# A change to a kernel

A Trainium2 kernel in Tile. Each change is traced through the code before it is run; then its result is given, and at the end why.

## The inputs

From the reference program:

~~~python
kernel_name = 'mk_conv_seq_d2_conv_nchw1024_0b55bf'
~~~

The reference program's inputs, by name, type and shape:

~~~text
x: float32 [4, 1024, 56, 56]
L0_conv_w1: float32 [256, 1024, 1, 1]
L0_conv_b1: float32 [256]
L0_conv_w_off: float32 [18, 256, 3, 3]
L0_conv_b_off: float32 [18]
L0_conv_w2: float32 [256, 256, 3, 3]
L0_conv_b2: float32 [256]
L0_conv_w3: float32 [1024, 256, 1, 1]
L0_conv_b3: float32 [1024]
L1_conv_w1: float32 [256, 1024, 1, 1]
L1_conv_b1: float32 [256]
L1_conv_g1: float32 [256]
L1_conv_be1: float32 [256]
L1_conv_w2: float32 [256, 256, 3, 3]
L1_conv_b2: float32 [256]
L1_conv_g2: float32 [256]
L1_conv_be2: float32 [256]
L1_conv_w3: float32 [1024, 256, 1, 1]
L1_conv_b3: float32 [1024]
L1_conv_g3: float32 [1024]
L1_conv_be3: float32 [1024]
L1_conv_residual_scale: float32 [1]
~~~

## The kernel

This version passes the check below. Parts that the changes do not touch are left out, as marked.

~~~python
from contextlib import ExitStack
import concourse.bass as bass
import concourse.tile as tile
from concourse import mybir
from concourse.masks import make_identity
from concourse._compat import with_exitstack
F32 = mybir.dt.float32
I32 = mybir.dt.int32
AF = mybir.ActivationFunctionType
ALU = mybir.AluOpType
N, CIN, H, W = 4, 1024, 56, 56
CB = 256
KC = CIN // 128
KB = CB // 128
HW = H * W
ROWS = 8
BLK = ROWS * W
NJ = H // ROWS
NB = N * NJ
PW = W + 2
TAPS = 9
OFFS = 2 * TAPS
QUADS = H // 4 // 2
HALF = 4 * QUADS
PIECE = QUADS * W
SEQ = (1, 2, 3, 4, 0, 5)
TARGET = (0, 0, 1, 2, 3, 3)
WIN = (2, 4, 5)
EARLY = (2, 4)
SIZES = (512, 512, 512, 512, 384, 384, 320)
STARTS = [sum(SIZES[:j]) for j in range(NJ)]
NTILES = (HW + 127) // 128
NT = 4
R2S = 5
# ... lines 35 to 44 left out
for _n, _k in (("a_b1", KB), ("a_b2", KB), ("a_b3", KC),
               ("b1", KB), ("g1", KB), ("be1", KB),
# ... lines 47 to 52 left out
def deform_bottleneck_then_bn_bottleneck(
# ... lines 54 to 64 left out
    chan: bass.AP,
    res_scale: bass.AP,
    out: bass.AP,
):
    nc = tc.nc
    const = ctx.enter_context(tc.tile_pool(name="const", bufs=1))
    dram = ctx.enter_context(tc.tile_pool(name="dram", bufs=1, space=bass.MemoryType.DRAM))
    x_v = x.rearrange("n (k p) h w -> n p k (h w)", p=128)
    out_v = out.rearrange("n (k p) h w -> n p k (h w)", p=128)
    x1_d = dram.tile([N, CIN, HW], F32, tag="x1_d", name="x1_d")
    x1_v = x1_d.rearrange("n (k p) q -> n p k q", p=128)
    u0_d = dram.tile([128, KB * 3 * CB], F32, tag="u0_d", name="u0_d")
    y1_d = dram.tile([N, CB, HW], F32, tag="y1_d", name="y1_d")
    y1_v = y1_d.rearrange("n (k p) q -> n p k q", p=128)
    tables = [
        dram.tile([TROWS, 2, CB], F32, tag=f"table{n}", name=f"table{n}") for n in range(N)
    ]
# ... lines 82 to 88 stand in the diff
    def cols(name, k):
        c = COLS[name]
# ... lines 91 to 98 stand in the diff
            nc.vector.bn_aggr(mv[:, i, :], stats[:, i])
        return scale_shift_of(mv[:, :, 0], mv[:, :, 1], k, g, be, name)
    def scale_shift_of(mean, var, k, g, be, name, bias=None):
        sc = const.tile([128, k], F32, tag=f"sc_{name}", name=f"sc_{name}")
        sh = const.tile([128, k], F32, tag=f"sh_{name}", name=f"sh_{name}")
        nc.scalar.activation(sc, var, AF.Sqrt, bias=eps_t)
        nc.vector.reciprocal(sc, sc)
        nc.vector.tensor_mul(sc, sc, g)
        if bias is None:
            nc.vector.tensor_mul(sh, mean, sc)
            nc.vector.tensor_sub(sh, be, sh)
        else:
            nc.vector.tensor_add(sh, mean, bias)
            nc.vector.tensor_sub(sh, bias, sh)
            nc.vector.tensor_mul(sh, sh, sc)
# ... lines 114 to 120 stand in the diff
    m_t = const.tile([128, 1], F32, tag="m_t", name="m_t")
    sp = const.tile([128, 1], F32, tag="sp", name="sp")
    nc.vector.tensor_scalar_mul(e_t, s_t, -1.0)
    nc.vector.tensor_tensor(e_t, e_t, s_t, ALU.min)
    nc.scalar.activation(e_t, e_t, AF.Exp)
    nc.vector.tensor_scalar_add(u_t, e_t, 1.0)
# ... lines 127 to 135 left out
    nc.vector.tensor_scalar_max(sp, s_t, 0.0)
# ... lines 137 to 139 left out
    us = {}
    with ExitStack() as l0:
        wp = l0.enter_context(tc.tile_pool(name="w_l0", bufs=1))
        l0a = ExitStack()
        wa = l0a.enter_context(tc.tile_pool(name="w_l0a", bufs=1, side="right"))
        xin = l0a.enter_context(tc.tile_pool(name="xin", bufs=4, side="right"))
        worka = l0a.enter_context(tc.tile_pool(name="work_a", bufs=1, side="right"))
        xres = l0.enter_context(tc.tile_pool(name="xres", bufs=5))
        gat = l0.enter_context(tc.tile_pool(name="gat", bufs=8))
        work = l0.enter_context(tc.tile_pool(name="work", bufs=2))
        w3p = l0.enter_context(tc.tile_pool(name="work3", bufs=3))
        positions = l0.enter_context(tc.tile_pool(name="positions", bufs=1))
# ... lines 152 to 157 stand in the diff
        boff = wp.tile([128, 2 * TAPS], F32, tag="boff", name="boff")
        w2 = wp.tile([128, 7, TAPS, 128], F32, tag="w2", name="w2")
        w3 = wp.tile([128, KB, CIN], F32, tag="w3", name="w3")
        c1w = wp.tile([128, KC, CB], F32, tag="c1w", name="c1w")
        def load_later():
            w2_v = a_w2.rearrange("(h p) t (o m) -> o h p t m", p=128, m=128)
# ... lines 164 to 172 left out
        pos = wp.tile([128, NTILES, TAPS, 2], F32, tag="pos", name="pos")
        pix_i = wp.tile([128, NTILES], I32, tag="pix_i", name="pix_i")
        nc.gpsimd.iota(pix_i, pattern=[[128, NTILES]], base=0, channel_multiplier=1)
        pix = wp.tile([128, NTILES], F32, tag="pix", name="pix")
        nc.vector.tensor_copy(pix, pix_i)
        row = wp.tile([128, NTILES, 2], F32, tag="row", name="row")
        late = wp.tile([128, NTILES], F32, tag="late", name="late")
        nc.vector.tensor_scalar(late, pix, 0.5, 1.0 / W, op0=ALU.add, op1=ALU.mult)
# ... lines 181 to 184 left out
        nc.vector.scalar_tensor_tensor(
            row[:, :, 1], row[:, :, 0], -float(W), pix, ALU.mult, ALU.add
        )
        for k in range(TAPS):
            for d, step in ((0, k // 3 - 1), (1, k % 3 - 1)):
                nc.vector.tensor_scalar(
                    pos[:, :, k, d], row[:, :, d], float(step), None, op0=ALU.add
                )
        def load_zeros():
            zero = w3p.tile([128, CB], F32, tag="s", name="zero", bufs=8)
            nc.vector.memset(zero[: PW + 2], 0.0)
            for n in range(N):
# ... lines 197 to 206 left out
        xts = {}
        def load_x(n, j, kk):
            if n == N:
                return
            if (n, j) == (0, 0):
                nc.sync.dma_start(w1[:, kk : kk + 2], w1_v[:, kk : kk + 2])
# ... lines 213 to 218 stand in the diff
            xts[n, j, kk] = xt
        zero_col = wp.tile([128, 1], F32, tag="zero_col", name="zero_col")
        nc.vector.memset(zero_col, 0.0)
        def begin_with(z, bias):
            nc.scalar.activation(
                z, zero_col.to_broadcast([128, z.shape[1]]), AF.Identity, bias=bias
            )
        BEGUN, LAST = "begun", "last"
        def run(jobs):
            next(jobs[0])
            yield BEGUN
            next(jobs[1])
            for i, job in enumerate(jobs):
                if i == len(jobs) - 1:
                    yield LAST
                yield from job
                if i + 2 < len(jobs):
                    next(jobs[i + 2])
        for i in range(2):
            z = psz.tile([128, 512], F32, tag="z", name=f"z_{i}")
            for c in range(4):
                nc.tensor.matmul(
                    z[:, c * 128 : (c + 1) * 128], ident, ident, start=(c == 0), stop=True,
                    skip_group_check=True,
                )
        def stage_a(n, j):
            b = n * NJ + j
            f = feat
            def clip(h, acc, bias):
                nc.scalar.activation(
                    f[:, h, :, 1 : 1 + W],
                    acc.rearrange("p (r w) -> p r w", w=W),
# ... lines 251 to 262 left out
            following = (n, j + 1) if j + 1 < NJ else (n + 1, 0)
            if n == 0:
                sums = [
                    pst.tile([128, 512], F32, tag=f"tap{2 * (j % 2) + h}", name=f"acc1_{b}_{h}")[
                        :, :BLK
                    ]
                    for h in range(KB)
                ]
# ... lines 271 to 278 stand in the diff
            else:
                def channels(h):
                    z = psz.tile([128, 512], F32, tag="z", name=f"acc1_{b}_{h}")[:, :BLK]
                    begin_with(z, col("a_b1", h))
                    yield
# ... lines 284 to 290 stand in the diff
                yield from run([channels(h) for h in range(KB)])
            if j > 1:
                yield from stage_b(n, j - 2)
            yield None
            ft = worka.tile([128, QFULL + 1, CB], F32, tag="ft", name=f"ft_{b}")
            for half in range(2):
                tp = ps1.tile([128, 2, CB], F32, tag="bank", name=f"ftp_{b}_{half}")
                for i in range(2):
                    t = 2 * half + i
                    m = 128 if t < QFULL else QREST
                    for h in range(KB):
                        fv = f[:, h].rearrange("p r w -> p (r w)")
                        nc.tensor.transpose(
                            tp[:m, i, h * 128 : (h + 1) * 128],
                            fv[:, t * 128 : t * 128 + m],
                            ident,
                        )
                yield CB
                if half == 0:
                    nc.scalar.copy(ft[:, 0:2, :], tp)
                else:
                    nc.scalar.copy(ft[:, 2, :], tp[:, 0, :])
                    nc.scalar.copy(ft[:QREST, 3, :], tp[:QREST, 1, :])
            q = PW * (ROWS * j + 1)
            for corner, s in enumerate((0, PW)):
                r = q - s + TPAD
                nc.sync.dma_start(
                    tables[n][r : r + QFULL * 128, corner, :].rearrange("(t p) c -> p t c", p=128),
                    ft[:, :QFULL, :],
                )
# ... lines 321 to 326 stand in the diff
                    nc.tensor.matmul(
                        pm[64 * h : 64 * h + 64, :],
                        woff[:, h, kj, :],
                        f[:, h, :, kj : kj + W],
                        start=(kj == 0),
                        stop=(kj == 2),
                    )
            yield 3 * BLK
            part = worka.tile([128, BLK], F32, tag="part", name=f"part_{b}")
            nc.scalar.copy(part, pm)
            for ki in range(3):
                y0, y1 = ROWS * j + 1 - ki, ROWS * (j + 1) + 1 - ki
                lo, hi = max(y0, 0), min(y1, H)
                for h in range(KB):
                    to = (3 * h + ki) * OFFS
                    at = 64 * h + ki * OFFS
                    nc.sync.dma_start(
                        offc[to : to + OFFS, lo * W : hi * W],
                        part[at : at + OFFS, (lo - y0) * W : (hi - y0) * W],
                    )
        def stage_b(n, j):
            t0 = STARTS[j] // 128
            nt = (SIZES[j] + 127) // 128
            wts[n, j] = positions.tile([128, 4, nt, TAPS], F32, tag=f"wts{j}", name=f"wts_{n}_{j}")
            idxs[n, j] = positions.tile([128, nt, TAPS], I32, tag=f"idxs{j}", name=f"idxs_{n}_{j}")
# ... lines 352 to 354 left out
            for t in range(nt):
                nc.tensor.transpose(
                    po[:, t],
                    offc[:, (t0 + t) * 128 : (t0 + t + 1) * 128],
                    ident[:rows, :rows],
                )
            yield nt * 128
            shape = [128, NT, TAPS, 2]
            o = work.tile(shape, F32, tag="o", name=f"o_{n}_{j}", bufs=1)[:, :nt]
            oi = work.tile(shape, I32, tag="oi", name=f"oi_{n}_{j}", bufs=1)[:, :nt]
            fl = work.tile(shape, F32, tag="fl", name=f"fl_{n}_{j}", bufs=1)[:, :nt]
            hi = work.tile(shape, F32, tag="hi", name=f"hi_{n}_{j}", bufs=1)[:, :nt]
            lo = work.tile(shape, F32, tag="lo", name=f"lo_{n}_{j}", bufs=1)[:, :nt]
            off = worka.tile([128, BLK], F32, tag="part", name=f"off_{n}_{j}")
# ... lines 369 to 377 left out
            nc.vector.tensor_scalar(o, o, -1.0, float(H), op0=ALU.max, op1=ALU.min)
            nc.vector.tensor_copy(oi, o)
            nc.vector.tensor_scalar(fl, oi, float(H - 1), None, op0=ALU.min)
# ... lines 381 to 387 left out
            nc.vector.scalar_tensor_tensor(
                o[:, :, :, 0], fl[:, :, :, 0], float(PW), fl[:, :, :, 1], ALU.mult, ALU.add
            )
            nc.vector.tensor_scalar(
                idxs[n, j], o[:, :, :, 0], float(PW + 1 + TPAD), None, op0=ALU.add
            )
        taps = [(n, j, k) for n in range(N) for j in range(NJ) for k in range(TAPS)]
        samples, turned, accs, r2s = {}, {}, {}, {}
        def sample(n, j, k):
            size = SIZES[j]
            for t in range((size + 127) // 128):
                m = min(128, size - t * 128)
                g = gat.tile([128, 4 * CB], F32, tag="g", name=f"g_{n}_{j}_{k}_{t}")
# ... lines 401 to 408 left out
                s = w3p.tile([128, CB], F32, tag="s", name=f"s_{n}_{j}_{k}_{t}", bufs=8)
                wt = wts[n, j][:m, :, t, k : k + 1]
                nc.scalar.activation(s[:m], g[:m, 0:CB], AF.Copy, scale=wt[:, 0])
                for corner in range(1, 4):
                    nc.vector.scalar_tensor_tensor(
                        s[:m],
                        g[:m, corner * CB : (corner + 1) * CB],
# ... lines 416 to 421 left out
        def turn(n, j, k):
            size = SIZES[j]
            half = size // 2
            sts = w3p.tile([128, 7, 256], F32, tag="sts", name=f"sts_{n}_{j}_{k}", bufs=2)
# ... lines 426 to 429 left out
            for t in range((size + 127) // 128):
                m = min(128, size - t * 128)
                s = samples.pop((n, j, k, t))
                for h in range(KB):
                    nc.tensor.transpose(
                        banks[h][:, t * 128 : t * 128 + m],
                        s[:m, h * 128 : (h + 1) * 128],
                        ident[:m, :m],
                    )
            for h, to in ((0, sts[:, 0:3:2, :half]), (1, sts[:, 3:5, :half])):
                nc.scalar.copy(to, banks[h][:, :size].rearrange("p (e q) -> p e q", e=2))
# ... lines 441 to 446 left out
        def tap(n, j, k):
            size = SIZES[j]
            half = size // 2
# ... lines 450 to 456 left out
            for i, (a, b) in enumerate(PRODUCTS):
                nc.tensor.matmul(
# ... lines 459 to 462 left out
                    stop=(k == TAPS - 1),
                    skip_group_check=True,
                )
            if k == TAPS - 1:
                r2 = work.tile([128, KB, 512], F32, tag="r2", name=f"r2_{n}_{j}", bufs=R2S)
                p3, p5, p4 = (
                    w3p.tile([128, CB], F32, tag="p", name=f"p{i}_{n}_{j}", bufs=3)[:, :half]
                    for i in (3, 5, 4)
                )
                r = [[r2[:, o, e * half : (e + 1) * half] for e in range(2)] for o in range(KB)]
                nc.scalar.copy(r2[:, 0, :size], accs[n, j][0][:, :size])
                nc.scalar.copy(p3, sums[2])
                nc.scalar.copy(p5, sums[3])
                nc.scalar.copy(r2[:, 1, :size], accs[n, j][2][:, :size])
# ... lines 477 to 485 left out
                for o in range(KB):
                    nc.scalar.activation(
                        r2[:, o, :size], r2[:, o, :size], AF.Relu, bias=col("a_b2", o)
                    )
                r2s[n, j] = r2
        def stage_c(n, j):
            b = n * NJ + j
            size = SIZES[j]
            blk = slice(STARTS[j], STARTS[j] + size)
            r2 = r2s.pop((n, j))
            xrs, x1ts, y1s = {}, {}, []
            def load(k):
                if k < KC:
                    xrs[k] = xres.tile([128, 512], F32, tag="xr", name=f"xr_{b}_{k}")[:, :size]
                    nc.sync.dma_start(xrs[k], x_v[n, :, k, blk])
            def wide(k):
                z = psz.tile([128, 512], F32, tag="z", name=f"pr_{b}_{k}")[:, :size]
                nc.scalar.copy(z, xrs[k])
                load(k + 5)
                yield
                for h in range(KB):
                    nc.tensor.matmul(
                        z,
                        w3[:, h, k * 128 : (k + 1) * 128],
                        r2[:, h, :size],
# ... lines 511 to 513 left out
                    )
                yield KB * size
                x1t = w3p.tile([128, 512], F32, tag="x1t", name=f"x1t_{b}_{k}", bufs=X1S)
                x1ts[k] = x1t = x1t[:, :size]
                nc.scalar.activation(x1t, z, AF.Relu, bias=col("a_b3", k))
                nc.sync.dma_start(x1_v[n, :, k, blk], x1t)
# ... lines 520 to 528 stand in the diff
                yield
                for i in range(KC // 2):
                    k = part * KC // 2 + i
                    nc.tensor.matmul(
                        z,
                        c1w[:, k, h * 128 : (h + 1) * 128],
                        x1ts[k],
                        start=False,
                        stop=(i == KC // 2 - 1),
                        skip_group_check=True,
# ... lines 539 to 547 stand in the diff
                + [first(h, 0) for h in range(KB)]
                + [wide(k) for k in range(KC // 2 + 1, KC)]
                + [first(h, 1) for h in range(KB)]
            )
# ... lines 552 to 557 stand in the diff
        def filters():
            pool = l1.enter_context(tc.tile_pool(name="filters", bufs=1, side="right"))
            many = KB * (HALF + 2) * W
            ends = pool.tile([128, many], F32, tag="rows", name="ends")
            each = KB * 3 * CB
            w_0, w_2 = ends[:, :each], ends[:, each : 2 * each]
            for p in range(1, 5):
                u[p] = pool.tile([128, KB, 3, CB], F32, tag=f"u{p}", name=f"u{p}")
# ... lines 566 to 569 left out
            yield
            stt = nc.vector.scalar_tensor_tensor
            nc.vector.tensor_add(u1, w_0, w_2)
            yield
            nc.vector.tensor_sub(u2, u3, u1)
            yield
            nc.vector.tensor_add(u1, u3, u1)
            yield
            nc.vector.tensor_scalar_mul(u2, u2, 1.0 / 6)
            nc.vector.tensor_scalar_mul(u1, u1, -1.0 / 6)
            yield
            stt(u4, w_2, 4.0, w_0, ALU.mult, ALU.add)
            yield
            stt(u3, u3, 2.0, u4, ALU.mult, ALU.add)
            yield
            stt(u4, u4, 2.0, u3, ALU.mult, ALU.subtract)
            yield
            nc.vector.tensor_scalar_mul(u3, u3, 1.0 / 24)
            nc.vector.tensor_scalar_mul(u4, u4, 1.0 / 24)
            yield
            nc.vector.tensor_scalar_mul(w_0, w_0, 0.25)
            nc.sync.dma_start(u0_d, w_0)
            yield
            flat = pool.tile([128, many], F32, tag="rows", name="rows")
            first_rows.append(flat.rearrange("p (h r w) -> p h r w", h=KB, w=W))
            raw_rows(first_rows[0][:, :, : HALF + 1], 0, 0)
            yield
# ... lines 597 to 602 stand in the diff
            yield
            nc.vector.tensor_add(w_1, w_1, us[p])
            nc.vector.tensor_scalar_mul(w_1, w_1, 0.5)
            yield
            nc.vector.tensor_sub(us[p], us[p], w_1)
            yield
        def raw_rows(to, n, half):
            lo = HALF * half
            for h in range(KB):
                nc.sync.dma_start(
                    to[:, h].rearrange("p r w -> p (r w)"),
                    y1_v[n, :, h, lo * W : (lo + HALF + 1 - half) * W],
                )
        for kk in range(0, KC, 2):
            load_x(0, 0, kk)
        woff_in = worka.tile([128, QFULL + 1, CB], F32, tag="ft", name="woff_in")
# ... lines 619 to 628 left out
        for kk in range(0, KC, 2):
            load_x(0, 1, kk)
        nc.sync.dma_start(boff, a_boff.to_broadcast([128, 2 * TAPS]))
        nc.vector.tensor_tensor(
            pos.rearrange("p t k d -> p t (k d)"),
            pos.rearrange("p t k d -> p t (k d)"),
            boff.rearrange("p (o c) -> p o c", o=1).to_broadcast([128, NTILES, 2 * TAPS]),
            ALU.add,
        )
        for j in range(NJ):
# ... lines 639 to 644 left out
        first_ones = [(n, j) for n in range(1, N) for j in range(NJ)]
        last_ones = []
        share = (
            len(first_ones) * (KB * KC * BLK + 3 * BLK + 2 * CB + NT * 128)
            + (N * HW - SIZES[-1]) * 2 * KB * KC
        ) / (N * HW * TAPS)
        running = []
        def due(n, j, k):
            if n + 1 == N or (j, k) != (NJ - 1, TAPS - 3):
                return False
            return (first_ones and first_ones[0][0] == n + 1) or {stage, upcoming} & set(running)
        def next_stage(n, j, passed):
            if first_ones and first_ones[0][0] == n + 1 and first_ones[0][1] <= j + 1:
                if first_ones[0][1] <= passed * (NJ + 1) or not last_ones:
                    running.append(stage_a(*first_ones.pop(0)))
                    return running[-1]
            if last_ones:
                return stage_c(*last_ones.pop(0))
            return None
        for _ in last_positions(0):
            pass
        ahead = iter(taps)
# ... lines 667 to 673 stand in the diff
            nxt = next(ahead, None)
# ... lines 675 to 688 stand in the diff
            while budget > 0 or due(n, j, k):
                if stage is None:
                    stage = waiting or upcoming
                    if stage is None:
                        stage = next_stage(n, j, passed)
                        if stage is None:
                            break
                    elif stage is upcoming:
                        upcoming = None
                cost = next(stage, 0)
                if cost == LAST:
                    upcoming = next_stage(n, j, passed)
                    if upcoming is not None:
                        next(upcoming)
                elif cost == 0:
                    if stage is waiting:
                        waiting = None
                    stage = None
                elif cost in (None, BEGUN):
                    if not due(n, j, k):
# ... lines 709 to 723 stand in the diff
        psq = l1.enter_context(tc.tile_pool(name="psq", bufs=4, space=bass.MemoryType.PSUM))
        psb = l1.enter_context(tc.tile_pool(name="psb", bufs=4, space=bass.MemoryType.PSUM))
        wino = l1.enter_context(tc.tile_pool(name="wino", bufs=1))
        stt = nc.vector.scalar_tensor_tensor
        v, vs = [], []
        for p in range(6):
# ... lines 730 to 732 left out
            v.append(t)
            width = W if p in WIN else PW // 2
            vs.append(wino.tile([128, QUADS, KB, width], F32, tag=f"vs{p}", name=f"vs{p}"))
        u[0] = wino.tile([128, KB, 3, CB], F32, tag="u0", name="u0")
        nc.sync.dma_start(u[0], u0_d.rearrange("p (h j o) -> p h j o", h=KB, j=3))
        u[5] = wino.tile([128, KB, 3, CB], F32, tag="u5", name="u5")
        nc.sync.dma_start(u[5], b_w2.rearrange("(h p) (i j) o -> i p h j o", p=128, j=3)[2])
        for p in range(6):
            if p not in us:
                us[p] = wino.tile([128, KB, CB], F32, tag=f"us{p}", name=f"us{p}")
        sum_t = wino.tile([128, KB, QUADS, W], F32, tag="sum_t", name="sum_t")
        far_t = wino.tile([128, KB, QUADS, W], F32, tag="far_t", name="far_t")
        parts = [(n, half) for n in range(N) for half in range(2)]
        def by_rows(flat):
            return flat.rearrange("p (r h w) -> p r h w", h=KB, w=W)
        rows_t = first_rows[0]
        size = (HALF + 2) * KB * W
        first_d = by_rows(y2[N - 2].rearrange("p h q -> p (h q)")[:, :size])
        next_d = by_rows(rows_t.rearrange("p h r w -> p (h r w)"))
        edge = wino.tile([128, KB, W], F32, tag="edge", name="edge")
        def load(i):
            n, half = parts[i]
            d = next_d if i else first_d
            pieces = []
            if i == 0:
                for h in range(KB):
                    pieces.append((d[:, 1:, h, :], rows_t[:, h, : HALF + 1, :], h))
            else:
                lo = HALF * half
                land = y2[N - 1].rearrange("p h (r w) -> p h r w", w=W)[
                    :, :, lo : lo + HALF + 1 - half
                ]
                if half:
                    nc.sync.dma_start(edge, y1_v[n, :, :, (lo - 1) * W : lo * W])
                raw_rows(land, n, half)
                for h in range(KB):
                    if half:
                        pieces.append((d[:, 0, h, :], edge[:, h], h))
                    pieces.append((d[:, 1 : 1 + HALF + 1 - half, h, :], land[:, h], h))
            nc.gpsimd.memset(d[:, HALF + 1 if half else 0], 0.0)
            for to, of, h in pieces:
                for e in range(2):
                    c = slice(e * (W // 2), (e + 1) * (W // 2))
                    nc.scalar.activation(
                        to[..., c],
                        of[..., 1 - e : W : 2],
                        AF.Relu,
                        bias=sh1[:, h : h + 1],
                        scale=sc1[:, h : h + 1],
                    )
            return d
        def inputs(i, d, ps):
            half_c = PW // 2
            for p in ps:
                if p in WIN and i:
                    nc.gpsimd.memset(v[p][:, :, :, 0:1], 0.0)
            for hs in [slice(h, h + 1) for h in range(KB)] if i == 0 else [slice(0, KB)]:
                def row(r):
                    return d[:, r : r + 4 * (QUADS - 1) + 1 : 4, hs, :]
                def of(p):
                    return v[p][:, :, hs, 1 : 1 + W]
                if len(ps) == 2:
                    p, q = ps
                    x = of(q)
# ... lines 797 to 803 left out
                    stt(of(p), y, float(p + 1) / 2, x, ALU.mult, ALU.add)
                    stt(of(q), y, -float(p + 1) / 2, x, ALU.mult, ALU.add)
                else:
                    (p,) = ps
                    r = 0 if p == 0 else 1
                    stt(of(p), row(r + 2), -5.0, row(r + 4), ALU.mult, ALU.add)
                    stt(of(p), row(r), 4.0, of(p), ALU.mult, ALU.add)
                for p in ps:
                    if p in WIN:
                        x0, x1 = v[p][:, :, hs, 1:half_c], v[p][:, :, hs, half_c : 2 * half_c - 1]
                        nc.vector.tensor_add(vs[p][:, :, hs, : W // 2], x1, x0)
                        nc.vector.tensor_sub(vs[p][:, :, hs, W // 2 :], x0, x1)
                        x = v[p][:, :, hs].rearrange("p r h (e c) -> p r h e c", e=2)
                        to, nxt = x[..., : half_c - 1], x[..., 1:]
                        nc.vector.tensor_sub(to, nxt, to)
# ... lines 819 to 823 left out
        half_w = W // 2
        def rows_of(n, half, r):
            t = y2[n].rearrange("p o (r w) -> p o r w", w=W)
            r0 = HALF * half + r
            return t[:, :, r0 : r0 + 4 * (QUADS - 1) + 1 : 4, :]
        def halves(i, p):
            n, half = parts[i]
            to = rows_of(n, half, TARGET[p])
            return to[:, :, :, 0:W:2], to[:, :, :, 1:W:2]
# ... lines 833 to 835 left out
        def products(ps, terms, first=False, last=False, alone=False):
            for o in range(KB):
                of = slice(o * 128, (o + 1) * 128)
                pairs = [(wt[:, h, of], x[:, :, h]) for h in range(KB) for wt, x in terms]
                for j, (wt, x) in enumerate(pairs):
                    nc.tensor.matmul(
# ... lines 842 to 844 left out
                        start=first and j == 0 and (alone or o == 0),
# ... lines 846 to 848 left out
        def begin(i, p):
            even, odd = halves(i, p)
            q = bank(psq, "q", i, p, half_w)
            if p in WIN:
                products(q, [(us[p], vs[p][..., half_w:])], first=True)
                nc.scalar.activation(odd, q, AF.Copy, scale=-2.0)
                return q
            x0, x1 = v[p][..., : PW // 2], v[p][..., PW // 2 :]
            products(
                q,
                [(u[p][:, :, c], x1[..., c // 2 : c // 2 + half_w]) for c in (0, 2)],
                first=True,
            )
            b = bank(psb, "b", i, p, half_w + 1)
            products(b, [(u[p][:, :, 1], x0)], first=True, last=True, alone=True)
            for o in [slice(o, o + 1) for o in range(KB)] if p == 1 else [slice(0, KB)]:
                bias = col("b2", o.start) if p == 1 else 0.0
                nc.scalar.activation(odd[:, o], q[:, o], AF.Identity, bias=bias)
                nc.scalar.activation(
                    even[:, o], b[:, o, :, :half_w], AF.Identity, bias=bias, scale=-1.0
                )
            nc.vector.tensor_add(odd, odd, b[..., 1:])
            return q
        def middle(i, p, q):
            if p in WIN:
                even, _ = halves(i, p)
                products(q, [(u[p][:, :, 1], vs[p][..., :half_w])])
                nc.scalar.copy(even, q)
# ... lines 877 to 882 stand in the diff
                b = bank(psb, "b", i, p, half_w)
                products(b, [(u[p][:, :, 0], x0)], first=True, last=True, alone=True)
                nc.vector.tensor_add(odd, odd, q)
                nc.vector.tensor_sub(even, even, b)
            else:
                products(
                    q,
                    [(us[p], vs[p][..., :half_w]), (u[p][:, :, 2], vs[p][..., 1 : 1 + half_w])],
                    last=True,
# ... lines 892 to 902 stand in the diff
            elif p == 4:
                nc.vector.tensor_add(far_t, r[2], r[3])
                nc.vector.tensor_sub(r[3], r[2], r[3])
                for o in range(KB):
                    stt(r[2][:, o], far_t[:, o], 4.0, sum_t[:, o], ALU.mult, ALU.add)
                nc.vector.tensor_add(sum_t, sum_t, far_t)
# ... lines 909 to 919 stand in the diff
        ENDS = (0, len(parts) - 1)
        between = len(parts) - 2
        CUTS = 2
        moved = wino.tile([128, 2, KB, between * CUTS], F32, tag="moved", name="moved")
        mv_0 = wino.tile([128, KB, 2], F32, tag="mv_0", name="mv_0")
        away = wino.tile([128, KB], F32, tag="away", name="away")
        passed = wino.tile([128, HALF * W // CUTS], F32, tag="passed", name="passed")
        in_sum = wino.tile([128, 2, KB], F32, tag="in_sum", name="in_sum")
        def reference():
            for o in range(KB):
                nc.vector.bn_aggr(mv_0[:, o, :], y2_stats[:, o, 3 : 3 + 4 * 6])
            nc.vector.tensor_scalar_mul(away, mv_0[:, :, 0], -1.0)
        def passes(i):
            n, half = parts[i]
            size = HALF * W // CUTS
            for o in range(KB):
                for c in range(CUTS):
                    at = half * HALF * W + c * size
                    k = (i - 1) * CUTS + c
                    for f, func in enumerate((AF.Identity, AF.Square)):
                        nc.scalar.activation(
                            passed,
                            y2[n][:, o, at : at + size],
# ... lines 943 to 946 left out
                        yield
        def gather():
            count = float(between * HALF * W)
            whole = y2_stats[:, :, 0:3]
            nc.vector.tensor_reduce(in_sum, moved, mybir.AxisListType.X, ALU.add)
            nc.vector.memset(whole[:, :, 0], count)
            stt(whole[:, :, 1], in_sum[:, 0], 1.0 / count, mv_0[:, :, 0], ALU.mult, ALU.add)
            nc.vector.tensor_mul(in_sum[:, 0], in_sum[:, 0], in_sum[:, 0])
            stt(
                whole[:, :, 2], in_sum[:, 0], -1.0 / count, in_sum[:, 1], ALU.mult, ALU.add
            )
        ds = {0: load(0)}
# ... lines 959 to 967 stand in the diff
        for i, p in [(i, p) for i in range(len(parts)) for p in SEQ] + [(len(parts), None)]:
            begun = begin(i, p) if p is not None else None
            if before is not None:
                j, q, _ = before
                end(*before)
                if j + 1 < len(parts) and q in (2, 4, 0, 5):
                    inputs(j + 1, ds[j + 1], (q - 1, q) if q in (2, 4) else (q,))
                if q == SEQ[-1]:
                    if j == 0:
                        reference()
                    elif j not in ENDS:
# ... lines 979 to 981 left out
                if (j, q) == (len(parts) - 1, SEQ[-2]):
                    gather()
            if p is not None:
                middle(i, p, begun)
            if p == SEQ[0] and i + 1 < len(parts):
                ds[i + 1] = load(i + 1)
            before = (i, p, begun)
    sc2, sh2 = scale_shift(y2_stats, KB, cols("g2", KB), cols("be2", KB), "bn2")
    l3 = ExitStack()
    ps2 = l3.enter_context(tc.tile_pool(name="ps2_l1", bufs=1, space=bass.MemoryType.PSUM))
    ps1 = l3.enter_context(tc.tile_pool(name="ps1_l1", bufs=6, space=bass.MemoryType.PSUM))
    fin = ctx.enter_context(tc.tile_pool(name="fin", bufs=FIN))
    c3w = fin.tile([128, KB, CIN], F32, tag="c3w", name="c3w", bufs=1)
    nc.sync.dma_start(c3w, b_w3.rearrange("(h p) o -> p h o", p=128))
    quarter = c3w.rearrange("p h (r e m) -> p e h r m", e=2, m=128)
    c3s = fin.tile([128, 4, KC // 2, 128], F32, tag="c3s", name="c3s", bufs=1)
# ... lines 998 to 1002 left out
    def wide(n, j, k, name):
        pz = ps1.tile([128, BLK], F32, tag="bank", name=f"{name}_{n}_{j}_{k}")
        for h in range(KB):
            nc.tensor.matmul(
                pz,
                c3w[:, h, k * 128 : (k + 1) * 128],
                y2[n][:, h, j * BLK : (j + 1) * BLK],
# ... lines 1010 to 1013 left out
    stat = ctx.enter_context(tc.tile_pool(name="stat", bufs=1))
    gram = stat.tile([128, KB, KB, 128], F32, tag="gram", name="gram")
    both = stat.tile([128, KB, 2], F32, tag="both", name="both")
    ref, dev = both[:, :, 0], both[:, :, 1]
    ref_all = stat.tile([128, CB], F32, tag="ref_all", name="ref_all")
    ones = stat.tile([128, 1], F32, tag="ones", name="ones")
    nc.vector.memset(ones, 1.0)
    prod = stat.tile([128, KB, CIN], F32, tag="prod", name="prod")
    mom = stat.tile([128, 3, KC], F32, tag="mom", name="mom")
    chunks = [(n, at, min(128, HW - at)) for n in range(N) for at in range(0, HW, 128)]
# ... lines 1024 to 1036 stand in the diff
            nc.gpsimd.memset(yt[:, :, CB : CB + 1], 1.0)
            ms = [m for _, _, m in chunks[i : i + 2]]
            for c in range(2) if min(ms) < 128 else (slice(0, 2),):
                m = ms[c] if isinstance(c, int) else 128
                of = ref_all if isinstance(c, int) else (
                    ref_all.rearrange("p (o c) -> p o c", o=1).to_broadcast([128, 2, CB])
                )
                nc.vector.tensor_tensor(yt[:m, c, :CB], tp[:m, c, :], of[:m], ALU.subtract)
        def moments(i, yt):
            for c, (n, at, m) in enumerate(chunks[i : i + 2]):
                for h in range(KB):
                    nc.tensor.matmul(
                        acc_g[:, h, : CB + 1 - h * 128],
                        yt[:m, c, h * 128 : (h + 1) * 128],
                        yt[:m, c, h * 128 :],
# ... lines 1052 to 1054 left out
        def relu(n, at, to):
            for h in range(KB):
                ys = y2[n][:, h, at:to]
                nc.scalar.activation(
                    ys, ys, AF.Relu, bias=sh2[:, h : h + 1], scale=sc2[:, h : h + 1]
                )
        relu(0, 0, 128)
# ... lines 1062 to 1075 stand in the diff
        for i in range(0, len(chunks), 2):
            n, at, m = chunks[i + 1]
# ... lines 1078 to 1084 stand in the diff
            if before is not None:
                moments(*before)
            before = (i, yt)
        moments(*before)
        total = float(N * HW)
        nc.vector.tensor_scalar_mul(gram[:, 0], acc_g[:, 0, :CB].rearrange("p (b c) -> p b c", c=128), 1.0 / total)
        nc.vector.tensor_scalar_mul(gram[:, 1, 1], acc_g[:, 1, :128], 1.0 / total)
        nc.vector.tensor_scalar_mul(dev[:, 0:1], acc_g[:, 0, CB : CB + 1], 1.0 / total)
        nc.vector.tensor_scalar_mul(dev[:, 1:2], acc_g[:, 1, 128:129], 1.0 / total)
        nc.vector.tensor_add(ref, ref, dev)
        raw = {}
        def ahead(count):
            for _ in range(count):
                j, k = divmod(len(raw), KC)
                t = stat.tile([128, BLK], F32, tag=f"raw{j}_{k}", name=f"raw_{j}_{k}")
# ... lines 1100 to 1104 left out
        nc.tensor.transpose(mirror[:, :128], gram[:, 0, 1], ident)
# ... lines 1106 to 1108 left out
        def sums(k, at, of, by):
            for h in range(KB):
                nc.tensor.matmul(
                    pm3[:, k, at],
                    of[:, h, k * 128 : (k + 1) * 128],
                    ones if by is None else by[:, h],
# ... lines 1115 to 1137 left out
    sc3, sh3 = scale_shift_of(
        mom[:, 0], mom[:, 2], KC, cols("g3", KC), cols("be3", KC), "bn3", bias=cols("b3", KC)
# ... lines 1140 to 1145 left out
    def move(issue, k, two, t, store):
        for (n, j), of in [(two[0], t)] if neighbours(two) else zip(
            two, (t[:, :BLK], t[:, BLK:])
        ):
            blk = slice(j * BLK, j * BLK + of.shape[1])
            if store:
                issue(out_v[n, :, k, blk], of)
            else:
                issue(of, x1_v[n, :, k, blk])
    def load_x1(two, k):
        t = fin.tile([128, 2 * BLK], F32, tag="x1f", name=f"x1f_{two[0][0]}_{two[0][1]}_{k}")
        move(nc.sync.dma_start, k, two, t, False)
        return t
    def add(t, k, e, ps):
        to = t[:, e * BLK : (e + 1) * BLK]
        nc.vector.scalar_tensor_tensor(to, ps, sc3[:, k : k + 1], to, ALU.mult, ALU.add)
# ... lines 1162 to 1165 left out
    for n in range(N):
        twos += [((n, j), (n, j + 1)) for j in range(0, NJ - 1, 2)]
        if n % 2 == 0:
            twos.append(((n, NJ - 1), (n + 1, NJ - 1)))
    tsum = ctx.enter_context(tc.tile_pool(name="tsum", bufs=2))
    quarters = {}
    def sums_of_input(two):
        (b11, b21), (b12, b22) = (
            [y2[n][:, h, j * BLK : (j + 1) * BLK] for h in range(KB)] for n, j in two
        )
        t = tsum.tile([128, 4, BLK], F32, tag="t", name=f"t_{two[0][0]}_{two[0][1]}")
# ... lines 1177 to 1232 left out
    for i in range(len(pairs) + 1):
        now = None
        if i < len(pairs):
            two, r = pairs[i]
            now = Pair(i, two, r)
            at = twos.index(two) + 1
# ... lines 1239 to 1254 left out
def kernel(**inputs):
# ... lines 1256 to 1287 left out
    for name, v in laid.items():
        v = _np.ascontiguousarray(v)
        arrays[f"in_{name}_dram"] = v
        args.append(
            nc.dram_tensor(
# ... lines 1293 to 1295 left out
    args.append(nc.dram_tensor("out_0_dram", (N, CIN, H, W), F32, kind="ExternalOutput").ap())
# ... lines 1297 to 1300 left out
~~~

## The check

Each version is built for the chip and then run in the instruction-level simulator with its race detector on. The run must end, and the outputs must be finite and agree with the reference within bounds. A version can fail by a data race, a semaphore race, a deadlock, NaN or inf, wrong values, a read of memory that it has not written, or a refusal by the build. The simulator fills memory that was never written with NaN and refuses most reads of bytes that still belong to an earlier tile. Tile gives a tile its slot at its first write; tiles of one tag take their slots in the order in which the code first writes them, while other ready work may be reordered; a deadlock over slots is found when the kernel is built. The race detector takes semaphore waits and drains, with what follows from them, as order. Queue order serves between TensorE's matmuls and transposes, except in the row-tile case below; on another engine it does not order a compute instruction's write after an earlier compute instruction's read, whatever the distance. It also counts as data races, when nothing orders them, two engines on one PSUM bank and 32-partition quadrant, reads included; two matmuls from different row tiles of one tiling mode into one bank and quadrant; and two Pool instructions in which different Q7 cores both read or both write the same 16 partitions, the cores being counted from each operand's start partition. A wait on an engine's compute instruction covers its earlier compute instructions. Most reads of SBUF or PSUM bytes last written under another tensor's name are refused, padding included.

## Change 1, to the kernel above

~~~diff
--- before.py
+++ after.py
@@ -82,7 +82,7 @@
     ident = const.tile([128, 128], F32, tag="ident", name="ident")
     make_identity(nc, ident)
     ch = const.tile([128, NCOLS], F32, tag="ch", name="ch")
-    nc.sync.dma_start(ch, chan)
+    nc.scalar.dma_start(ch, chan)
     def col(name, k):
         c = COLS[name] + k
         return ch[:, c : c + 1]
@@ -91,8 +91,9 @@
         return ch[:, c : c + k]
     eps_t = const.tile([128, 1], F32, tag="eps", name="eps_t")
     nc.vector.memset(eps_t, EPS)
-    y1_stats = const.tile([128, KB, NB * 6], F32, tag="y1_stats", name="y1_stats")
-    y2_stats = const.tile([128, KB, 3 + 2 * 4 * 6], F32, tag="y2_stats", name="y2_stats")
+    y1_stats = const.tile([128, KB, (NB - 1) * 6], F32, tag="y1_stats", name="y1_stats")
+    y1_ends = const.tile([128, KB, 3 + 6], F32, tag="y1_ends", name="y1_ends")
+    y2_stats = const.tile([128, KB, 3 + (2 * 4 + 1) * 6], F32, tag="y2_stats", name="y2_stats")
     def scale_shift(stats, k, g, be, name):
         mv = const.tile([128, k, 2], F32, tag=f"mv_{name}", name=f"mv_{name}")
         for i in range(k):
@@ -114,7 +115,7 @@
             nc.vector.tensor_add(sh, sh, be)
         return sc, sh
     s_t = const.tile([128, 1], F32, tag="s_t", name="s_t")
-    nc.sync.dma_start(s_t, res_scale.to_broadcast([128, 1]))
+    nc.scalar.dma_start(s_t, res_scale.to_broadcast([128, 1]))
     e_t = const.tile([128, 1], F32, tag="e_t", name="e_t")
     u_t = const.tile([128, 1], F32, tag="u_t", name="u_t")
     d_t = const.tile([128, 1], F32, tag="d_t", name="d_t")
@@ -152,6 +153,7 @@
         pst = l0.enter_context(tc.tile_pool(name="pst", bufs=1, space=bass.MemoryType.PSUM))
         ps1 = l0.enter_context(tc.tile_pool(name="ps1", bufs=2, space=bass.MemoryType.PSUM))
         psz = l0.enter_context(tc.tile_pool(name="psz", bufs=2, space=bass.MemoryType.PSUM))
+        y1_t = [wp.tile([128, 512], F32, tag=f"y1_{h}", name=f"y1_{h}") for h in range(KB)]
         w1 = wa.tile([128, KC, CB], F32, tag="w1", name="w1")
         w1_v = a_w1.rearrange("(k p) o -> p k o", p=128)
         woff = wa.tile([128, KB, 3, 64], F32, tag="woff", name="woff")
@@ -213,6 +215,9 @@
             if n == 0:
                 xt = gat.tile([128, 4 * CB], F32, tag="g", name=f"xt_{n}_{j}_{kk}")
                 xt = xt[:, : 2 * BLK].rearrange("p (k q) -> p k q", k=2)
+            elif (n, j) == (1, 1):
+                xt = work.tile([128, KB, 512], F32, tag="r2", name=f"xt_{n}_{j}_{kk}", bufs=R2S)
+                xt = xt[:, :, :BLK]
             else:
                 xt = xin.tile([128, 2, BLK], F32, tag="xt", name=f"xt_{n}_{j}_{kk}")
             nc.sync.dma_start(xt, x_v[n, :, kk : kk + 2, j * BLK : (j + 1) * BLK])
@@ -271,8 +276,8 @@
                 for k in range(KC):
                     for h in range(KB):
                         product(h, k, sums[h], k == 0)
-                    if k % 2 and j + 2 <= NJ:
-                        load_x(*((0, j + 2) if j + 2 < NJ else (1, 0)), k - 1)
+                    if k % 2:
+                        load_x(*((0, j + 2) if j + 2 < NJ else (1, j + 2 - NJ)), k - 1)
                     yield KB * BLK
                 for h in range(KB):
                     clip(h, sums[h], col("a_b1", h))
@@ -284,7 +289,7 @@
                     for k in range(KC):
                         product(h, k, z, False)
                         if k % 2:
-                            if h == KB - 1:
+                            if h == KB - 1 and following != (1, 1):
                                 load_x(*following, k - 1)
                             yield 2 * BLK
                     clip(h, z, 0.0)
@@ -321,6 +326,7 @@
                 nc.sync.dma_start(
                     tables[n][r + QFULL * 128 : r + QB, corner, :], ft[:QREST, QFULL, :]
                 )
+            yield None
             pm = ps1.tile([128, BLK], F32, tag="bank", name=f"pm_{b}")
             for kj in range(3):
                 for h in range(KB):
@@ -520,9 +526,7 @@
             def first(h, part):
                 z = psz.tile([128, 512], F32, tag="z", name=f"acc3_{b}_{h}_{part}")[:, :size]
                 if part == 0:
-                    y1s.append(
-                        w3p.tile([128, 512], F32, tag="y1", name=f"y1_{b}_{h}", bufs=2)[:, :size]
-                    )
+                    y1s.append(y1_t[h][:, :size])
                     begin_with(z, col("b1", h))
                 else:
                     nc.scalar.copy(z, y1s[h])
@@ -539,9 +543,12 @@
                     )
                     if i % 2:
                         yield 2 * size
+                if part == 1:
+                    at = b * 6 if b < NB - 1 else 3
+                    to = y1_stats if b < NB - 1 else y1_ends
+                    nc.vector.bn_stats(to[:, h, at : at + 6], z)
                 nc.scalar.copy(y1s[h], z)
                 if part == 1:
-                    nc.vector.bn_stats(y1_stats[:, h, b * 6 : b * 6 + 6], y1s[h])
                     nc.sync.dma_start(y1_v[n, :, h, blk], y1s[h])
             jobs = (
                 [wide(k) for k in range(KC // 2 + 1)]
@@ -552,6 +559,14 @@
             for k in range(5):
                 load(k)
             yield from run(jobs)
+        def statistics():
+            mv = const.tile([128, KB, 2], F32, tag="mv_y1", name="mv_y1")
+            count = float(N * HW - SIZES[-1])
+            for h in range(KB):
+                nc.vector.bn_aggr(mv[:, h, :], y1_stats[:, h])
+            nc.vector.memset(y1_ends[:, :, 0], count)
+            nc.vector.tensor_copy(y1_ends[:, :, 1], mv[:, :, 0])
+            nc.vector.tensor_scalar_mul(y1_ends[:, :, 2], mv[:, :, 1], count)
         def last_positions(n):
             for j in (NJ - 2, NJ - 1):
                 yield from stage_b(n, j)
@@ -597,6 +612,10 @@
             for p in EARLY:
                 us[p] = pool.tile([128, KB, CB], F32, tag=f"us{p}", name=f"us{p}")
                 yield from column_filters(p)
+            for p in (1, 3):
+                us[p] = pool.tile([128, KB, CB], F32, tag=f"us{p}", name=f"us{p}")
+                nc.vector.tensor_add(us[p], u[p][:, :, 0], u[p][:, :, 1])
+                yield
         def column_filters(p):
             w_0, w_1, w_2 = (u[p][:, :, j] for j in range(3))
             nc.vector.tensor_add(us[p], w_0, w_2)
@@ -667,7 +686,7 @@
         sample(*next(ahead))
         sample(*next(ahead))
         turn(*taps[0])
-        stage, upcoming, extra, budget = None, None, None, 0.0
+        stage, upcoming, extra, done, budget = None, None, None, None, 0.0
         for i, (n, j, k) in enumerate(taps):
             if i + 1 < len(taps):
                 turn(*taps[i + 1])
@@ -675,14 +694,15 @@
             if nxt is not None:
                 sample(*nxt)
             tap(n, j, k)
-            if k == TAPS - 1:
-                last_ones.append((n, j))
+            if done is not None:
+                last_ones.append(done)
+            done = (n, j) if k == TAPS - 1 else None
             if (j, k) == (0, 0):
                 waiting = last_positions(n) if n else None
             if (n, j, k) == (N - 1, 1, 0):
                 l0a.close()
                 extra = filters()
-            if extra and k in (1, 4, 7):
+            if extra and k in (1, 3, 5, 7):
                 next(extra, None)
             budget += share * SIZES[j]
             passed = (STARTS[j] + SIZES[j] * k / TAPS) / HW
@@ -709,15 +729,20 @@
                         break
                 else:
                     budget -= cost
+        last_ones.append(done)
         while last_ones or stage or upcoming:
             if stage is None:
+                if upcoming is None and len(last_ones) == 1:
+                    statistics()
                 stage, upcoming = upcoming or stage_c(*last_ones.pop(0)), None
             for at in stage:
                 if at == LAST and last_ones:
                     upcoming = stage_c(*last_ones.pop(0))
                     next(upcoming)
             stage = None
-    sc1, sh1 = scale_shift(y1_stats, KB, cols("g1", KB), cols("be1", KB), "bn1")
+            if upcoming and not last_ones:
+                statistics()
+    sc1, sh1 = scale_shift(y1_ends, KB, cols("g1", KB), cols("be1", KB), "bn1")
     y2p = ctx.enter_context(tc.tile_pool(name="y2", bufs=1))
     y2 = [y2p.tile([128, KB, HW], F32, tag=f"y2_{n}", name=f"y2_{n}") for n in range(N)]
     with l1:
@@ -877,6 +902,10 @@
         def end(i, p, q):
             n, half = parts[i]
             even, odd = halves(i, p)
+            closing = (i, p) == (len(parts) - 1, SEQ[-1])
+            if closing:
+                for to, c in ((odd, 1), (even, 0)):
+                    nc.vector.tensor_add(to, to, far_t[..., c:W:2])
             if p in WIN:
                 x0, x1 = v[p][..., :half_w], v[p][..., PW // 2 : PW // 2 + half_w]
                 products(q, [(u[p][:, :, 2], x1)], last=True)
@@ -892,11 +921,12 @@
                 )
                 nc.vector.tensor_sub(even, even, q)
             r = [rows_of(n, half, k) for k in range(4)]
-            def stats(k):
+            def stats(k, of=None, more=0):
                 if i in ENDS:
+                    of = r[k] if of is None else of
                     for o in range(KB):
-                        at = 3 + (ENDS.index(i) * 4 + k) * 6
-                        nc.vector.bn_stats(y2_stats[:, o, at : at + 6], r[k][:, o])
+                        at = 3 + (ENDS.index(i) * 4 + k + more) * 6
+                        nc.vector.bn_stats(y2_stats[:, o, at : at + 6], of[:, o])
             if p == 2:
                 nc.vector.tensor_add(sum_t, r[0], r[1])
                 nc.vector.tensor_sub(r[1], r[0], r[1])
@@ -909,11 +939,18 @@
                 for o in range(KB):
                     stt(far_t[:, o], r[3][:, o], 8.0, r[1][:, o], ALU.mult, ALU.add)
                     stt(r[1][:, o], r[3][:, o], 2.0, r[1][:, o], ALU.mult, ALU.add)
-                stats(1)
-                stats(2)
+                if i == 0:
+                    stats(1)
+                    stats(2)
             elif p == 0:
                 nc.vector.tensor_add(r[0], r[0], sum_t)
                 stats(0)
+                if i:
+                    stats(1)
+                    stats(2)
+            elif closing:
+                stats(3, even)
+                stats(3, odd, 1)
             elif p == 5:
                 nc.vector.tensor_add(r[3], r[3], far_t)
                 stats(3)
@@ -959,9 +996,9 @@
         for ps in ((1, 2), (3, 4), (0,), (5,)):
             inputs(0, ds[0], ps)
             for p in ps:
-                if p not in WIN:
+                if p == 0:
                     nc.vector.tensor_add(us[p], u[p][:, :, 0], u[p][:, :, 1])
-                elif p not in EARLY:
+                elif p in WIN and p not in EARLY:
                     for _ in column_filters(p):
                         pass
         before, passing = None, iter(())
@@ -1024,13 +1061,15 @@
     with ExitStack() as l2:
         pixp = l2.enter_context(tc.tile_pool(name="pixels", bufs=3))
         acc_g = ps2.tile([128, KB, 512], F32, tag="acc", name="acc_g")
-        def pixels(i):
+        def pixels(i, between=None):
             tp = ps1.tile([128, 2, CB], F32, tag="bank", name=f"tp_{i}")
             for c, (n, at, m) in enumerate(chunks[i : i + 2]):
                 for h in range(KB):
                     nc.tensor.transpose(
                         tp[:m, c, h * 128 : (h + 1) * 128], y2[n][:, h, at : at + m], ident
                     )
+                if c == 0 and between is not None:
+                    between()
             yt = pixp.tile([128, 2, CB + 1], F32, tag="ytp", name=f"ytp_{i}")
             return tp, yt
         def centred(i, tp, yt):
@@ -1062,14 +1101,15 @@
         nc.vector.tensor_reduce(ref, y2[0][:, :, :128], mybir.AxisListType.X, ALU.add)
         nc.vector.tensor_scalar_mul(ref, ref, 1.0 / 128)
         first = ps1.tile([128, 512], F32, tag="bank", name="first")
-        for h in range(KB):
-            nc.tensor.matmul(
-                first[:, h * 128 : (h + 1) * 128],
-                ref[:, h : h + 1].to_broadcast([128, 128]),
-                ident,
-                start=True,
-                stop=True,
-            )
+        def mean_row():
+            for h in range(KB):
+                nc.tensor.matmul(
+                    first[:, h * 128 : (h + 1) * 128],
+                    ref[:, h : h + 1].to_broadcast([128, 128]),
+                    ident,
+                    start=True,
+                    stop=True,
+                )
         relu(0, 128, BLK)
         done = 1
         before = None
@@ -1078,7 +1118,7 @@
             while done * BLK < n * HW + at + m:
                 relu(done // NJ, done % NJ * BLK, (done % NJ + 1) * BLK)
                 done += 1
-            tp, yt = pixels(i)
+            tp, yt = pixels(i, mean_row if i == 0 else None)
             if i == 0:
                 nc.vector.tensor_copy(ref_all, first[:, :CB])
             centred(i, tp, yt)
~~~

### Trace

1. Hunks in order.
- `ch` and `s_t` loads move to the scalar queue.
- `y1_stats` shrinks to (NB-1)*6 = 162 columns; `y1_ends` [128,2,9] is new; `y2_stats` grows to 57.
- `y1_t`: two fixed tiles in `wp`, replacing w3p tag "y1".
- `load_x`: x for (1,1) goes to `work` tag "r2"; it is called in stage_a(0,6), and stage_a(1,0) skips it.
- stage_a: one more `yield None` before `pm`.
- `first`: `bn_stats` reads PSUM `z`; the last block writes `y1_ends`.
- `statistics()`: aggregates `y1_stats` into a triple of `y1_ends`.
- filters: `us[1]`, `us[3]` are made early; the step runs at k in (1,3,5,7).
- tap loop: `last_ones` gets a block one tap later.
- `end`: the closing part adds `far_t` first and takes stats of even and odd columns.
- `pixels`: `mean_row` is emitted between the transposes.

2. Scalar DMAs. Both are plain fp32 copies, which ACT may issue as HWDGE. Readers use the same tile handles, so Tile places the waits.

3. `y1_t`. Can block b+1 overwrite `y1_t[h]` before block b's store is done? `first(h, 0)` writes `nc.scalar.copy(y1s[h], z)`, and the store `nc.sync.dma_start(y1_v[n, :, h, blk], y1s[h])` was traced earlier on the same tile, giving a tracked WAR wait. In trace order, `next(upcoming)` advances only to BEGUN, which runs wide(0)'s opening, so no `first` of b+1 comes before b ends. Space: 2*2048 bytes move from w3p to wp.

4. `bn_stats` on `z`. VectorE may read PSUM fp32, with one PSUM input. The ScalarE copy then reads the same bank; the tracker serializes two engines on one bank. Columns are at most 512. Indices: b = 26 gives 156:162, the end of `y1_stats`; b = 27 gives `y1_ends` 3:9. All are in range.

5. Is `statistics()` run exactly once, after 27 blocks and before `scale_shift(y1_ends…)`? The last block (3,6) enters `last_ones` only after the tap loop, so it cannot have begun there.
- Stage idle, `upcoming` None, one left: the first test fires and the block is popped; at its end `upcoming` is None, so the second test does not fire.
- A stage still before LAST, one left: LAST pops (3,6) into `upcoming`; at the stage's end `if upcoming and not last_ones` fires. `upcoming` is then moved into `stage` and cleared.
- A stage past LAST with `upcoming` set and one left: the second test is false, `upcoming` becomes the stage, its LAST pops (3,6), and the second test fires at its end.

Each path gives one call, with every earlier `bn_stats` already traced. The triple (12544-320 = 12224, mean, var*count) has the form `gather` already uses in `whole`. Columns 0, 1, 2 and 3:9 are all written.

6. x in tag "r2". Stage_a(0,5) loads (1,0), four tiles for xin's four slots; stage_a(0,6) loads (1,1), four of the five r2 slots. The view [128,2,448] matches the old shape. Does an r2 tile wait on a slot whose reader comes later? share = (21*9536 + 12224*32)/112896 = 5.24, so a tap at j = 0 adds 2682.
- With `last_ones` empty, `next_stage` admits (1,0), and (1,1) since 1 <= j+1.
- k=0 stops at BEGUN; k=1 spends 3584 and opens (1,1) at LAST; k=2 reaches None; k=3 the new None; k=4 ends (1,0) and starts (1,1), whose reads finish by about k=6.

r2(0,0) comes at k=8 with a fifth slot free anyway, and r2(0,1) nine taps later. Loads for (1,2) go into xin slots that stage_a(1,0) has read. (Lines 709 to 714 are left out; they could alter carried budget, but two blocks of work still precede r2(0,1).)

7. Does deferred `last_ones` exhaust the five r2 slots later? Through three images the budget is 3*147.8K; less 200K for stage_a, stage_c has done about 243K, or 1327 columns into image 2, in block 2. Live r2 tiles at (2,6,8) are then j = 2..6, five. Block 1 ended about 9.7K cost units, nearly six taps, earlier, so a one-tap delay fits. Should the lag be larger, stage_c(2,1) does not depend on r2(2,6), so the scheduler may issue it first.

8. New `yield None`. A break leaves the same stage pending, and `f` is rewritten only by the next stage_a's clip. `ps1` banks are held briefly on either side. At (3,0,0) about 6.7K of stage_c remains, so `last_positions(3)` runs within j = 0, before `l0a.close()`.

9. Filters. Printed yields: eleven up to `raw_rows`, six from two `column_filters`, two new: 19. Calls: j = 1..6 times four = 24, enough to finish. `us[1]` and `us[3]` equal the old sums, with `u[1]` and `u[3]` final by then; the later loop keeps p = 0 for the add and p = 5 for `column_filters`. Space on the right: 13440 + 4*6144 + 4*2048 = 46208 bytes, 4096 more than before. The l0a parts printed come to about 33.7 KB; `offc` (at least 12544 bytes) has its allocation left out, so the peak cannot be formed.

10. Closing. For (7,5), `begin` writes odd = -2q and `middle` writes even, both before `end` runs at the extra iteration. Is `far_t` still the p=4 value? `end(7,0)` touches only `r[0]` and stats, so it is. Adding it first to odd (c=1) and even (c=0) covers `r[3]` once; `elif closing` precedes `elif p == 5`, so it is not added twice. Stats slots: k=3 at 45:51, the extra at 51:57. Counts are 196 each, and aggregation weights by stored counts, as uneven blocks already need. Stats 1 and 2 for i=7 at p==0 read rows unchanged since p==4. All 57 columns are written.

11. `mean_row`. `tp` is first written, then `first`, in separate slots of six. `ref` is reduced earlier, and `ref_all` reads `first` after `pixels(0)`. Each group starts with its own flag, and nothing accumulates in that bank.

12. Weighing. No fault is found. The riskiest new access is x(1,1) in r2 slots, closed by `next_stage` emitting stage_a(1,1) during j = 0; the remaining doubt is the 4 KiB of earlier `us` space. The forecast is a pass.

Verdict before the run: it passes the check (chance of passing: 83 in 100).

### Result

The version passed the check.

## Why change 1 passed

A near version read memory that it had not written, or went out of bounds:

~~~text
RuntimeError: Attempt to read data for sbuf tensor y1_ends_77 (id: 10) accessed memory that's partially uninitialized
~~~

From that version to this one:

~~~diff
--- before.py
+++ after.py
@@ -733,4 +733,6 @@
         while last_ones or stage or upcoming:
             if stage is None:
+                if upcoming is None and len(last_ones) == 1:
+                    statistics()
                 stage, upcoming = upcoming or stage_c(*last_ones.pop(0)), None
             for at in stage:
~~~

The fragile place is the triple in `y1_ends` columns 0 to 2. Only `statistics()` writes it, while `scale_shift(y1_ends, ...)` aggregates all nine columns. Columns 3 to 8 come from the last block's `bn_stats`. The call must therefore be traced on whichever path the final drain takes, once blocks 0 to 26 have put their `bn_stats` into `y1_stats`.

The last block enters by `last_ones.append(done)` after the tap loop. It can then start in two ways. It may be popped at another block's `LAST`, and then `if upcoming and not last_ones` calls at that block's end. Or it may be popped as a fresh stage with `upcoming` None, and then only `if upcoming is None and len(last_ones) == 1` calls. The two exclude each other, since the last block is popped only once, and the first test wants `upcoming` None where the second wants it set.

The near version lacked only the test `if upcoming is None and len(last_ones) == 1`. Its message names `y1_ends` as partially uninitialized, which fits columns 0 to 2 unwritten and 3 to 8 written. The call was thus missed, so the last block was, by the code, popped fresh. The rule, that most reads of unwritten bytes are refused, this one among them, comes from the check and the message; the path follows from the code.

On a chip. No chip run of this version is shown, and a pass in the simulator leaves that open.

The trace in hindsight. Step 5 decided it: its first path, "Stage idle, `upcoming` None, one left", is the one the near version's message points to. Its list omits a stage already past LAST with `upcoming` None; that stage ends idle and reaches the same first test, so the conclusion stands.

Step 7 is false in "1327 columns": `stage_b` yields `nt * 128`, with nt = 3 from j = 4 on, so `stage_a` and `last_positions` have cost 21*9024 + 3*2432 + 2*768 = 198336; 3*147856 - 198336 = 245232, over 32 is 7663, less 6272 gives about 1391, so its "9.7K" is about 11.8K, about seven taps. Step 8's "6.7K" is then about 4.6K. Neither changes a conclusion.

Step 6 is false where it says that lines 709 to 714 are left out: they stand in the diff, and there the `break` leaves the carried budget as it is, so its tap-by-tap account needs no such reserve. Step 7's fallback, that the scheduler may issue `stage_c(2,1)` first, is a guess. Step 9 counted yields past left-out lines 566 to 569 and could not form the space peak. Its "33.7 KB" of printed parts is too much: the printed l0a tiles come to 29952 bytes, and the rest matches `feat`, whose allocation is left out. The pass settles that this version builds, with its space and its r2 slots.

To carry over. When a running statistic is closed early by a call placed in a drain loop, list every way the last item can become the current stage, and check that each way makes the call exactly once before the aggregate is read.
